# A change to a kernel

A Trainium2 kernel in raw Bass. Each change is traced through the code before it is run; then its result is given, and at the end why.

## The inputs

From the reference program:

~~~python
kernel_name = 'mk_cond_resid_d1_seqx_r2_7c2c72'
_drawn_inputs = setup_inputs
def setup_inputs(seed: int=0):
    np.random.seed(seed)
    _w = jnp.asarray
    def _rec_inputs():
        import jax
        import jax.numpy as jnp
        _rk = jax.random.key(seed)
        x = 7.22e-05 + 1 * jax.random.normal(jax.random.fold_in(_rk, 1), (32, 512, 512), jnp.float32)
        _lenS = 512 - jax.random.randint(jax.random.fold_in(_rk, 7), (32,), 0, max(1, 512 // 4) + 1, jnp.int32)
        _lenS2 = 512 - jax.random.randint(jax.random.fold_in(_rk, 8), (32,), 0, max(1, 512 // 4) + 1, jnp.int32)
        cond_512 = 0.0061147 + 1.02565 * jax.random.normal(jax.random.fold_in(_rk, 11), (32, 256), jnp.float32)
        return (x, cond_512)
    x, cond_512 = _rec_inputs()
    def _L0_cond_setup():
        import jax, jax.numpy as jnp
        import numpy as np
        import math
        HEAD_NUM = 16
        EPS = 1e-08
        def modulated_linear(x, s, aff_w, aff_b, w, b):
            style = s @ aff_w.T + aff_b
            w_mod = w[None, :, :] * style[:, None, :]
            demod = jax.lax.rsqrt(jnp.sum(w_mod * w_mod, axis=2) + EPS)
            w_mod = w_mod * demod[:, :, None]
            return jnp.einsum('bni,boi->bno', x, w_mod) + b
        key = jax.random.key(seed)
        ks = jax.random.split(key, 6)
        B, N, F, S = (8, 512, 512, 256)
        return {'x': jax.random.normal(ks[0], (B, N, F), dtype=jnp.float32), 's': jax.random.normal(ks[1], (B, S), dtype=jnp.float32), 'k_aff_w': jax.random.normal(ks[2], (F, S), dtype=jnp.float32) * 0.02, 'k_aff_b': jnp.ones((F,), dtype=jnp.float32), 'k_w': jax.random.normal(ks[3], (F, F), dtype=jnp.float32) * 0.02, 'k_b': jnp.zeros((F,), dtype=jnp.float32), 'o_aff_w': jax.random.normal(ks[4], (F, S), dtype=jnp.float32) * 0.02, 'o_aff_b': jnp.ones((F,), dtype=jnp.float32), 'o_w': jax.random.normal(ks[5], (F, F), dtype=jnp.float32) * 0.02, 'o_b': jnp.zeros((F,), dtype=jnp.float32)}
    _L0_cond_all = _L0_cond_setup()
    _L0_cond_in = {k: v for k, v in _L0_cond_all.items() if k in ('k_aff_w', 'k_aff_b', 'k_w', 'k_b', 'o_aff_w', 'o_aff_b', 'o_w', 'o_b')}
    del _L0_cond_all
    return {'x': x, 'cond_512': cond_512, 'L0_cond_k_aff_w': _L0_cond_in['k_aff_w'], 'L0_cond_k_aff_b': _L0_cond_in['k_aff_b'], 'L0_cond_k_w': _L0_cond_in['k_w'], 'L0_cond_k_b': _L0_cond_in['k_b'], 'L0_cond_o_aff_w': _L0_cond_in['o_aff_w'], 'L0_cond_o_aff_b': _L0_cond_in['o_aff_b'], 'L0_cond_o_w': _L0_cond_in['o_w'], 'L0_cond_o_b': _L0_cond_in['o_b']}
def setup_inputs(seed=0):
    import zlib
    import numpy as np
    out = dict(_drawn_inputs(seed))
    spreads = {'L0_cond_k_aff_b': (1.0, 0.2),
     'L0_cond_k_b': (0.0, 0.1),
     'L0_cond_o_aff_b': (1.0, 0.2),
     'L0_cond_o_b': (0.0, 0.1)}
    factors = {}
    for name, (base, spread) in spreads.items():
        noise = np.random.default_rng([zlib.crc32(name.encode()), seed]).standard_normal(out[name].shape)
        drawn = base * np.exp(spread * noise) if base else spread * noise
        out[name] = jnp.asarray(drawn.astype(out[name].dtype))
    for name, factor in factors.items():
        out[name] = (out[name] * factor).astype(out[name].dtype)
    return out
~~~

## The kernel

This version passes the check below.

~~~python
from contextlib import ExitStack
import concourse.bass as bass
from concourse import mybir
from concourse.alu_op_type import AluOpType as ALU
F32 = mybir.dt.float32
F32R = mybir.dt.float32r
ACT = mybir.ActivationFunctionType
AX_X = mybir.AxisListType.X
P = 128
B, N, F, S = 32, 512, 512, 256
H, D = 16, 32
C = F // P
HC = H // C
G = N // P
U = P // 8
Q = 4
SC = S // P
SLOTS = 4
SCALE = float(D) ** -0.5
EPS = 1e-8
DMA = 16
class Step:
    def __init__(self, lap, j, m=None):
        self.lap, self.j, self.m = lap, j, m
        self.t, self.k, self.sv, self.cd = (m is None or back <= m < B + back for back in range(4))
    def batch(self, back):
        return self.lap * SLOTS + (self.j - back)
    def times(self, per, back, more=0):
        return self.lap * (SLOTS * per) + (per * (self.j - back) + more)
    def first(self, steps):
        return self.m is not None and self.m < steps
def wait(eng, sem, value):
    if not isinstance(value, int) or value > 0:
        eng.wait_ge(sem, value)
def run_steps(eng, step, setup):
    for m in range(SLOTS):
        if m < len(setup):
            setup[m]()
        step(Step(m // SLOTS, m % SLOTS, m))
    with eng.Fori(1, B // SLOTS) as lap:
        for j in range(SLOTS):
            step(Step(lap, j))
    for m in range(B, B + 3):
        step(Step(m // SLOTS, m % SLOTS, m))
def build(nc, x, cond_t, k_aff_t, k_aff_b, k_w_t, k_b, o_aff_t, o_aff_b, o_w_t, o_b, ident_in, mask_in, out, demod_dram):
    x_v = x.rearrange("b (g p) i -> b p g i", p=P)
    out_v = out.rearrange("b (g p) o -> b g p o", p=P)
    with ExitStack() as ctx:
        def sb(name, shape, dtype=F32):
            return ctx.enter_context(nc.sbuf_tensor(name, shape, dtype))
        ident = sb("ident", [P, P])
        mask = sb("mask", [P, 32])
        wk = sb("wk", [P, 2, C, F], F32R)
        wo = sb("wo", [P, 2, C, F], F32R)
        o_bias = sb("o_bias", [P, F])
        k_bias = sb("k_bias", [P, C])
        factors = sb("factors", [P, B, 3 * C])
        cur = sb("cur", [P, SLOTS, 3 * C])
        demod_o = sb("demod_o", [P, F])
        xs = sb("xs", [P, SLOTS, G, F])
        xt = sb("xt", [P, 2, C, N], F32R)
        ks = sb("ks", [P, C, N])
        kt_in = sb("kt_in", [P, H, P])
        kt = sb("kt", [P, P, H])
        vs = sb("vs", [P, U, P])
        sm = sb("sm", [P, 2, 512])
        pr = sb("pr", [P, 2, 512])
        mx = sb("mx", [P, 2, U])
        den = sb("den", [P, 2, U])
        rden = sb("rden", [P, 2, U])
        pq = sb("pq", [P, 2, 512])
        pt = sb("pt", [P, G, U, P])
        ot = sb("ot", [P, H, P])
        oc = sb("oc", [P, C, N])
        os_ = sb("os_", [P, 2, C, N], F32R)
        yo = sb("yo", [P, 2, F])
        names = """style_in ident_in_sb wk_in rest_in wo_in demod_stored demod_row x_ready0 x_ready1 x_ready2 x_ready3 kt_landed
             oc_landed stored0 stored1 stored2 stored3
            style_k_ps var_k_ps style_o_ps var_o_ps wk_squared wo_squared wk_hi wo_hi wk_lo wo_lo
            root_k root_o link_k link_o zeroed
            xt_ps k_ps v_ps s_ps av_ps o_ps
            cur_style_k cur_demod_k cur_style_o kt_ready xt_hi xt_lo ks_ready vs_ready exp_ready ot_ready os_hi os_lo
            s_read max_ready shifted sum_ready inv_ready prob_ready turned pt_ready yo_ready
            x_bias_ready out_ready""".split()
        s = {name: ctx.enter_context(nc.semaphore(name)) for name in names}
        x_ready = [s[f"x_ready{j}"] for j in range(SLOTS)]
        stored = [s[f"stored{j}"] for j in range(SLOTS)]
        def bank_pair(name):
            return ctx.enter_context(nc.psum_tensor(name, [P, 2, 512], F32))
        ps_t = bank_pair("ps_t")
        ps_p = bank_pair("ps_p")
        ps_s = bank_pair("ps_s")
        ps_a = bank_pair("ps_a")
        stage_k = pt[:, :, :, :].rearrange("p g u f -> p (g u f)")
        wk_t = stage_k[:, 0:C * F].rearrange("p (c f) -> p c f", c=C)
        wk_sq = stage_k[:, C * F:2 * C * F].rearrange("p (c f) -> p c f", c=C)
        aff_k = stage_k[:, 2 * C * F:(2 * C + SC) * F].rearrange("p (k f) -> p k f", k=SC)
        wo_t = oc
        wo_sq = ot[:, :, :].rearrange("p h t -> p (h t)").rearrange("p (c f) -> p c f", c=C)
        aff_o = vs[:, :, :].rearrange("p u f -> p (u f)")[:, 0:SC * F].rearrange("p (k f) -> p k f", k=SC)
        var_o, tmp_o, inv_o = pr[0:B, 0, :], pr[0:B, 1, :], demod_o[0:B, :]
        small = yo[:, :, :].rearrange("p a f -> p (a f)")
        var_k, inv_k, tmp_k = (small[:, C * B * n:C * B * n + C * B] for n in range(3))
        style_sq = small[:, 3 * C * B:5 * C * B].rearrange("p (m c b) -> p m c b", m=2, c=C)
        cond = small[:, 5 * C * B:(5 * C + SC) * B].rearrange("p (c b) -> p c b", c=SC)
        aff_b = small[:, (5 * C + SC) * B:(5 * C + SC) * B + 2 * C].rearrange("p (m c) -> p m c", m=2)
        block = ctx.enter_context(nc.Block())
        @block.sync
        def _(sp):
            def early(value):
                if not isinstance(value, int):
                    sp.lower_val(value)
                return value
            def address(ap):
                early(ap.offset * 4)
                return ap
            def step(st):
                j = st.j
                if st.cd:
                    early(st.times(4, 3))
                    sp.wait_ge(s["ot_ready"], st.times(4, 3, 4))
                    wait(sp, s["os_hi"], st.times(4, 3))
                    wait(sp, s["os_lo"], st.times(4, 3))
                    for g in range(G):
                        for hh in range(HC):
                            sp.dma_start(oc[32 * hh:32 * hh + 32, :, P * g:P * g + P],
                                         ot[32 * g:32 * g + 32, hh:H:HC, :]).then_inc(s["oc_landed"], DMA)
                    row = address(demod_dram[st.batch(3), :].partition_broadcast(P))
                    wait(sp, s["yo_ready"], st.times(4, 3))
                    sp.dma_start(demod_o[:, :], row).then_inc(s["demod_row"], DMA)
                if st.t:
                    x_next = address(x_v[st.batch(0)])
                    if not st.first(SLOTS):
                        sp.wait_ge(stored[j], st.lap * (G * DMA))
                    sp.dma_start(xs[:, j, :, :], x_next).then_inc(x_ready[j], DMA)
                if st.k:
                    early(st.times(4, 1))
                    sp.wait_ge(s["ks_ready"], st.times(4, 1, 4))
                    wait(sp, s["kt_ready"], st.times(4, 1))
                    for hh in range(HC):
                        for g in range(G):
                            sp.dma_start(kt_in[32 * g:32 * g + 32, hh:H:HC, :],
                                         ks[32 * hh:32 * hh + 32, :, P * g:P * g + P]).then_inc(s["kt_landed"], DMA)
                if st.cd:
                    for g in range(G):
                        rows = address(out_v[st.batch(3), g])
                        sp.wait_ge(s["out_ready"], st.times(4, 3, g + 1))
                        sp.dma_start(rows, xs[:, (j - 3) % SLOTS, g, :]).then_inc(stored[(j - 3) % SLOTS], DMA)
            def load(pairs, sem):
                for src, dst in pairs:
                    sp.dma_start(dst, src).then_inc(s[sem], DMA)
            def setup_k():
                load(((cond_t.rearrange("(c p) b -> p c b", p=P), cond),
                      (k_aff_t.rearrange("(c p) i -> p c i", p=P), aff_k),
                      (k_aff_b, aff_b[:, 0, :])), "style_in")
                load(((k_w_t.rearrange("(c p) o -> p c o", p=P), wk_t),
                      (k_b, k_bias[:, :])), "wk_in")
                load(((ident_in, ident[:, :]),), "ident_in_sb")
            def setup_rest():
                load(((mask_in, mask[:, :]),
                      (o_b.partition_broadcast(P), o_bias[:, :])), "rest_in")
                load(((o_w_t.rearrange("(c p) o -> p c o", p=P), wo_t[:, :, :]),
                      (o_aff_t.rearrange("(c p) i -> p c i", p=P), aff_o),
                      (o_aff_b, aff_b[:, 1, :])), "wo_in")
            def store_demod():
                sp.wait_ge(s["link_o"], 7)
                sp.dma_start(demod_dram, inv_o).then_inc(s["demod_stored"], DMA)
                sp.wait_ge(s["demod_stored"], DMA)
            run_steps(sp, step, [setup_k, setup_rest, store_demod])
            for j in range(SLOTS):
                sp.wait_ge(stored[j], (B // SLOTS) * G * DMA)
        @block.tensor
        def _(pe):
            def attention_out(st, k):
                if k == 0:
                    pe.wait_ge(s["vs_ready"], st.times(4, 3, 4))
                    pe.wait_ge(s["pt_ready"], st.times(4, 3, 4))
                wait(pe, s["ot_ready"], st.times(4, 3, k - 1))
                for ul in range(4):
                    for g in range(G):
                        u = 4 * k + ul
                        last = nc.tensor.matmul(ps_a[32 * g:32 * g + 32, k % 2, P * ul:P * ul + P],
                                                vs[:, u, 32 * g:32 * g + 32], pt[:, g, u, :],
                                                start=True, stop=True)
                last.then_inc(s["av_ps"], 1)
            def v_rows(st, k):
                if k < 2 and (st.m is None or st.m <= B):
                    wait(pe, s["xt_lo"], st.times(4, 1, 3 + k))
                else:
                    wait(pe, s["vs_ready"], st.times(4, 2, k - 1))
                for ul in range(4):
                    u = 4 * k + ul
                    last = nc.tensor.transpose(ps_t[:, k % 2, P * ul:P * ul + P],
                                               kt[:, 8 * u:8 * u + 8, :].rearrange("p t h -> p (t h)"), ident[:, :])
                last.then_inc(s["v_ps"], 1)
            def scores_wait(st, g):
                if g == 0:
                    pe.wait_ge(s["kt_ready"], st.times(4, 2, 4))
                wait(pe, s["s_read"], st.times(4, 2, g - 1))
            def scores(st, g):
                for u in range(U):
                    for q in range(Q):
                        t = 8 * u + 2 * q
                        rows = kt[32 * g:32 * g + 32, t:t + 2, :].rearrange("p t h -> p (t h)")
                        last = nc.tensor.matmul(ps_s[32 * q:32 * q + 32, g % 2, 32 * u:32 * u + 32], rows, rows,
                                                start=True, stop=True)
                last.then_inc(s["s_ps"], 1)
            def x_transposes(st, c):
                if c == 0:
                    pe.wait_ge(x_ready[st.j], (st.lap + 1) * DMA)
                if c >= 2:
                    pe.wait_ge(s["xt_lo"], st.times(4, 0, c - 1))
                elif st.sv:
                    pe.wait_ge(s["vs_ready"], st.times(4, 2, 3 + c))
                else:
                    wait(pe, s["xt_lo"], st.times(4, 1, 3 + c))
                for g in range(G):
                    last = nc.tensor.transpose(ps_t[:, c % 2, P * g:P * g + P],
                                               xs[:, st.j, g, P * c:P * c + P], ident[:, :])
                last.then_inc(s["xt_ps"], 1)
            def product(bank, weight, w_cols, data, d_cols, weight_stationary, split_until=None):
                terms = [(a, b, i) for i in range(C) for a, b in ((0, 0), (0, 1), (1, 0))]
                for n, (a, b, i) in enumerate(terms):
                    w, d = weight[:, a, i, w_cols], data[:, b, i, d_cols]
                    if split_until and n % 3 == 0:
                        lo_ready, count = split_until
                        pe.wait_ge(lo_ready, count(i + 1))
                    stationary, moving = (w, d) if weight_stationary else (d, w)
                    last = nc.tensor.matmul(bank, stationary, moving, start=(n == 0), stop=(n == len(terms) - 1))
                return last
            def k_projection(st, c):
                if c >= 2:
                    pe.wait_ge(s["ks_ready"], st.times(4, 1, c - 1))
                elif st.first(4):
                    wait(pe, s["ks_ready"], st.times(4, 2, 3 + c))
                else:
                    pe.wait_ge(s["yo_ready"], st.times(4, 4, 3 + c))
                product(ps_p[:, c % 2, :], wk, slice(P * c, P * c + P), xt, slice(0, N), True,
                        (s["xt_lo"], lambda n: st.times(4, 1, n)) if c == 0 else None).then_inc(s["k_ps"], 1)
            def o_projection(st, g):
                if g < 2 and st.k:
                    pe.wait_ge(s["ks_ready"], st.times(4, 1, 3 + g))
                else:
                    wait(pe, s["yo_ready"], st.times(4, 3, g - 1))
                product(ps_p[:, g % 2, :], wo, slice(0, F), os_, slice(P * g, P * g + P), False,
                        (s["os_lo"], lambda n: st.times(4, 3, n)) if g == 0 else None).then_inc(s["o_ps"], 1)
            def step(st):
                if st.k:
                    k_projection(st, 0)
                if st.cd:
                    for k in range(4):
                        if st.sv and k == 3:
                            scores_wait(st, 0)
                        attention_out(st, k)
                elif st.sv:
                    scores_wait(st, 0)
                for g in range(4):
                    if st.sv:
                        scores(st, g)
                        if g < G - 1:
                            scores_wait(st, g + 1)
                        v_rows(st, g)
                    if st.k and g < C - 1:
                        k_projection(st, g + 1)
                for g in range(4):
                    if st.cd:
                        o_projection(st, g)
                    if st.t:
                        x_transposes(st, g)
            def styles(aff, bank, sem):
                for c in range(C):
                    for k in range(SC):
                        last = nc.tensor.matmul(bank[:, B * c:B * c + B], aff[:, k, P * c:P * c + P], cond[:, k, :],
                                                start=(k == 0), stop=(k == SC - 1))
                last.then_inc(s[sem], 1)
            def setup_k():
                pe.wait_ge(s["style_in"], 3 * DMA)
                styles(aff_k, ps_s[:, 0, :], "style_k_ps")
                pe.wait_ge(s["link_k"], 2)
                pe.wait_ge(s["wk_squared"], 1)
                for c in range(C):
                    for k in range(C):
                        last = nc.tensor.matmul(ps_s[:, 1, B * c:B * c + B], wk_sq[:, k, P * c:P * c + P],
                                                style_sq[:, 0, k, :], start=(k == 0), stop=(k == C - 1))
                last.then_inc(s["var_k_ps"], 1)
                pe.wait_ge(s["ident_in_sb"], DMA)
            def split_k():
                pe.wait_ge(s["wk_lo"], 1)
            def setup_o():
                pe.wait_ge(s["wo_in"], 3 * DMA)
                styles(aff_o, ps_a[:, 0, :], "style_o_ps")
                pe.wait_ge(s["link_o"], 2)
                pe.wait_ge(s["wo_squared"], 1)
                for k in range(C):
                    last = nc.tensor.matmul(ps_a[0:B, 1, :], style_sq[:, 1, k, :], wo_sq[:, k, :],
                                            start=(k == 0), stop=(k == C - 1))
                last.then_inc(s["var_o_ps"], 1)
                pe.wait_ge(s["wo_lo"], 1)
            run_steps(pe, step, [setup_k, split_k, setup_o])
        @block.scalar
        def _(act):
            def kt_rows(st, k):
                if k == 0:
                    act.wait_ge(s["kt_landed"], st.times(H * DMA, 2, H * DMA))
                    wait(act, s["s_ps"], st.times(4, 2))
                    wait(act, s["v_ps"], st.times(4, 2))
                nc.scalar.activation(kt[:, 32 * k:32 * k + 32, :],
                                     kt_in[:, :, 32 * k:32 * k + 32].rearrange("p h t -> p t h"),
                                     ACT.Copy).then_inc(s["kt_ready"], 1)
            def out_columns(st, k):
                if k == 0:
                    wait(act, s["oc_landed"], st.times(H * DMA, 3))
                act.wait_ge(s["av_ps"], st.times(4, 3, k + 1))
                nc.scalar.activation(ot[:, :, 32 * k:32 * k + 32],
                                     ps_a[:, k % 2, :].rearrange("p (t h) -> p h t", h=H),
                                     ACT.Copy).then_inc(s["ot_ready"], 1)
            def v_out(st, k):
                if k == 0:
                    wait(act, s["av_ps"], st.times(4, 2))
                act.wait_ge(s["v_ps"], st.times(4, 2, k + 1))
                nc.scalar.activation(vs[:, 4 * k:4 * k + 4, :], ps_t[:, k % 2, :].rearrange("p (u f) -> p u f", u=4),
                                     ACT.Copy).then_inc(s["vs_ready"], 1)
            def exps(st, g):
                act.wait_ge(s["shifted"], st.times(4, 2, g + 1))
                wait(act, s["turned"], st.times(4, 2, g - 1))
                nc.scalar.activation(pr[:, g % 2, :], sm[:, g % 2, :], ACT.Exp, scale=SCALE).then_inc(s["exp_ready"], 1)
            def spread(st, g):
                if g == 0:
                    wait(act, s["av_ps"], st.times(4, 2))
                act.wait_ge(s["turned"], st.times(4, 2, g + 1))
                for q in range(Q):
                    rows = slice(32 * q, 32 * q + 32)
                    last = nc.scalar.activation(pt[rows, g, :, 32 * q:32 * q + 32],
                                                pq[rows, g % 2, :].rearrange("p (u f) -> p u f", u=U), ACT.Copy)
                last.then_inc(s["pt_ready"], 1)
            def k_out(st, c):
                if c == 0:
                    act.wait_ge(s["cur_demod_k"], st.times(1, 1, 1))
                    wait(act, s["kt_landed"], st.times(H * DMA, 1))
                act.wait_ge(s["k_ps"], st.times(4, 1, c + 1))
                slot = (st.j - 1) % SLOTS
                nc.scalar.activation(ks[:, c, :], ps_p[:, c % 2, :], ACT.Identity, bias=k_bias[:, c:c + 1],
                                     scale=cur[:, slot, C + c:C + c + 1]).then_inc(s["ks_ready"], 1)
            def os_high(st, c):
                if c == 0:
                    act.wait_ge(s["cur_style_o"], st.times(1, 3, 1))
                    act.wait_ge(s["oc_landed"], st.times(H * DMA, 3, H * DMA))
                    wait(act, s["o_ps"], st.times(4, 3))
                slot = (st.j - 3) % SLOTS
                nc.scalar.activation(os_[:, 0, c, :], oc[:, c, :], ACT.Copy,
                                     scale=cur[:, slot, 2 * C + c:2 * C + c + 1]).then_inc(s["os_hi"], 1)
            def x_high(st, c):
                if c == 0:
                    act.wait_ge(s["cur_style_k"], st.times(1, 0, 1))
                    wait(act, s["k_ps"], st.times(4, 0))
                act.wait_ge(s["xt_ps"], st.times(4, 0, c + 1))
                nc.scalar.activation(xt[:, 0, c, :], ps_t[:, c % 2, :], ACT.Copy,
                                     scale=cur[:, st.j, c:c + 1]).then_inc(s["xt_hi"], 1)
            def current(st, back, sem):
                cols = {"cur_style_k": 0, "cur_demod_k": C, "cur_style_o": 2 * C}[sem]
                nc.scalar.activation(cur[:, (st.j - back) % SLOTS, cols:cols + C],
                                     factors[:, st.batch(back), cols:cols + C], ACT.Copy).then_inc(s[sem], 1)
            def step(st):
                if st.t:
                    current(st, 0, "cur_style_k")
                if st.k:
                    current(st, 1, "cur_demod_k")
                if st.cd:
                    current(st, 3, "cur_style_o")
                if st.sv:
                    kt_rows(st, 0)
                for k in range(4):
                    if st.sv and k < 3:
                        kt_rows(st, k + 1)
                for k in range(4):
                    if st.cd:
                        out_columns(st, k)
                if st.k:
                    k_out(st, 0)
                for g in range(4):
                    if st.sv:
                        v_out(st, g)
                        exps(st, g)
                    if st.cd and g == 2:
                        for c in range(C):
                            os_high(st, c)
                    if st.k and g < C - 1:
                        k_out(st, g + 1)
                    if st.sv and 0 < g < 3:
                        spread(st, g - 1)
                if st.t:
                    x_high(st, 0)
                    if not st.cd:
                        x_high(st, 1)
                if st.sv:
                    spread(st, 2)
                if st.t:
                    if st.cd:
                        x_high(st, 1)
                    x_high(st, 2)
                if st.sv:
                    spread(st, 3)
                if st.t:
                    x_high(st, 3)
            def setup_k():
                act.wait_ge(s["wk_in"], 2 * DMA)
                nc.scalar.activation(wk_sq, wk_t, ACT.Square).then_inc(s["wk_squared"], 1)
                nc.scalar.activation(wk[:, 0, :, :], wk_t, ACT.Copy).then_inc(s["wk_hi"], 1)
                act.wait_ge(s["link_k"], 3)
                nc.scalar.activation(tmp_k, var_k, ACT.Sqrt).then_inc(s["root_k"], 1)
            def demod_k_ready():
                act.wait_ge(s["link_k"], 8)
            def setup_o():
                act.wait_ge(s["wo_in"], 3 * DMA)
                nc.scalar.activation(wo_sq, wo_t[:, :, :], ACT.Square).then_inc(s["wo_squared"], 1)
                nc.scalar.activation(wo[:, 0, :, :], wo_t[:, :, :], ACT.Copy).then_inc(s["wo_hi"], 1)
                act.wait_ge(s["link_o"], 3)
                nc.scalar.activation(tmp_o, var_o, ACT.Sqrt).then_inc(s["root_o"], 1)
                act.wait_ge(s["zeroed"], 1)
            run_steps(act, step, [setup_k, demod_k_ready, setup_o])
        @block.vector
        def _(dve):
            def scores_in(st, g):
                r = g % 2
                blocks = sm[:, r, :].rearrange("p (u f) -> p u f", u=U)
                dve.wait_ge(s["s_ps"], st.times(4, 2, g + 1))
                wait(dve, s["exp_ready"], st.times(4, 2, g - 1))
                nc.vector.tensor_tensor(blocks, ps_s[:, r, :].rearrange("p (u f) -> p u f", u=U),
                                        mask[:, :].unsqueeze(1).to_broadcast([P, U, 32]), ALU.add).then_inc(s["s_read"], 1)
                dve.wait_ge(s["s_read"], st.times(4, 2, g + 1))
                nc.vector.tensor_reduce(mx[:, r, :], blocks, AX_X, ALU.max).then_inc(s["max_ready"], 1)
            def probabilities(st, g):
                r = g % 2
                blocks = pr[:, r, :].rearrange("p (u f) -> p u f", u=U)
                dve.wait_ge(s["exp_ready"], st.times(4, 2, g + 1))
                nc.vector.tensor_reduce(den[:, r, :], blocks, AX_X, ALU.add).then_inc(s["sum_ready"], 1)
                dve.wait_ge(s["sum_ready"], st.times(4, 2, g + 1))
                nc.vector.reciprocal(rden[:, r, :], den[:, r, :]).then_inc(s["inv_ready"], 1)
                dve.wait_ge(s["inv_ready"], st.times(4, 2, g + 1))
                nc.vector.tensor_tensor(blocks, blocks, rden[:, r, :].unsqueeze(2).to_broadcast([P, U, 32]),
                                        ALU.mult).then_inc(s["prob_ready"], 1)
                dve.wait_ge(s["prob_ready"], st.times(4, 2, g + 1))
                wait(dve, s["pt_ready"], st.times(4, 2, g - 1))
                nc.vector.transpose(pq[:, r, :], pr[:, r, :]).then_inc(s["turned"], 1)
            def os_low(st, c):
                slot = (st.j - 3) % SLOTS
                dve.wait_ge(s["os_hi"], st.times(4, 3, c + 1))
                nc.vector.scalar_tensor_tensor(
                    out=os_[:, 1, c, :], in0=oc[:, c, :], scalar=cur[:, slot, 2 * C + c:2 * C + c + 1],
                    in1=os_[:, 0, c, :].bitcast(F32), op0=ALU.mult, op1=ALU.subtract).then_inc(s["os_lo"], 1)
            def demodulated(st, g):
                if g == 0:
                    dve.wait_ge(s["demod_row"], st.times(DMA, 3, DMA))
                wait(dve, s["out_ready"], st.times(4, 3, g - 1))
                dve.wait_ge(s["o_ps"], st.times(4, 3, g + 1))
                nc.vector.tensor_tensor(yo[:, g % 2, :], ps_p[:, g % 2, :], demod_o[:, :], ALU.mult).then_inc(s["yo_ready"], 1)
            def x_low(st, c):
                dve.wait_ge(s["xt_hi"], st.times(4, 0, c + 1))
                nc.vector.scalar_tensor_tensor(out=xt[:, 1, c, :], in0=ps_t[:, c % 2, :], scalar=cur[:, st.j, c:c + 1],
                                               in1=xt[:, 0, c, :].bitcast(F32), op0=ALU.mult,
                                               op1=ALU.subtract).then_inc(s["xt_lo"], 1)
            def step(st):
                if st.sv:
                    scores_in(st, 0)
                    scores_in(st, 1)
                    probabilities(st, 0)
                    scores_in(st, 2)
                    probabilities(st, 1)
                if st.cd:
                    for c in range(C):
                        os_low(st, c)
                if st.sv:
                    scores_in(st, 3)
                if st.t and not st.cd:
                    x_low(st, 0)
                if st.sv:
                    probabilities(st, 2)
                if st.cd:
                    demodulated(st, 0)
                    if st.t:
                        x_low(st, 0)
                    demodulated(st, 1)
                elif st.t:
                    x_low(st, 1)
                if st.sv:
                    probabilities(st, 3)
                if st.t and st.cd:
                    x_low(st, 1)
                if st.cd:
                    demodulated(st, 2)
                if st.t:
                    x_low(st, 2)
                    x_low(st, 3)
                if st.cd:
                    demodulated(st, 3)
            def style(m, bank, sem):
                dst = factors[:, :, 2 * m * C:(2 * m + 1) * C].rearrange("p b c -> p c b")
                nc.vector.tensor_tensor(dst, bank[:, 0:C * B].rearrange("p (c b) -> p c b", c=C),
                                        aff_b[:, m, :].unsqueeze(2).to_broadcast([P, C, B]), ALU.add).then_inc(s[sem], 1)
                dve.wait_ge(s[sem], 1)
                nc.vector.tensor_tensor(style_sq[:, m, :, :], dst, dst, ALU.mult).then_inc(s[sem], 1)
            def inverse_root(var, inv, tmp, sem, root):
                dve.wait_ge(s[root], 1)
                nc.vector.reciprocal(inv, tmp).then_inc(s[sem], 1)
                dve.wait_ge(s[sem], 4)
                nc.vector.tensor_tensor(tmp, inv, inv, ALU.mult).then_inc(s[sem], 1)
                dve.wait_ge(s[sem], 5)
                nc.vector.scalar_tensor_tensor(out=tmp, in0=tmp, scalar=-0.5, in1=var,
                                               op0=ALU.mult, op1=ALU.mult).then_inc(s[sem], 1)
                dve.wait_ge(s[sem], 6)
                nc.vector.scalar_tensor_tensor(out=inv, in0=tmp, scalar=1.5, in1=inv,
                                               op0=ALU.add, op1=ALU.mult).then_inc(s[sem], 1)
            def setup_k():
                dve.wait_ge(s["style_k_ps"], 1)
                style(0, ps_s[:, 0, :], "link_k")
                dve.wait_ge(s["wk_hi"], 1)
                nc.vector.tensor_tensor(wk[:, 1, :, :], wk_t, wk[:, 0, :, :].bitcast(F32),
                                        ALU.subtract).then_inc(s["wk_lo"], 1)
                dve.wait_ge(s["var_k_ps"], 1)
                nc.vector.tensor_scalar(var_k, ps_s[:, 1, 0:C * B], EPS, None, ALU.add).then_inc(s["link_k"], 1)
                inverse_root(var_k, inv_k, tmp_k, "link_k", "root_k")
                dve.wait_ge(s["link_k"], 7)
                nc.vector.tensor_copy(factors[:, :, C:2 * C].rearrange("p b c -> p c b"),
                                      inv_k.rearrange("p (c b) -> p c b", c=C)).then_inc(s["link_k"], 1)
            def setup_o():
                dve.wait_ge(s["style_o_ps"], 1)
                style(1, ps_a[:, 0, :], "link_o")
                dve.wait_ge(s["wo_hi"], 1)
                nc.vector.tensor_tensor(wo[:, 1, :, :], wo_t[:, :, :], wo[:, 0, :, :].bitcast(F32),
                                        ALU.subtract).then_inc(s["wo_lo"], 1)
                dve.wait_ge(s["var_o_ps"], 1)
                nc.vector.tensor_scalar(var_o, ps_a[0:B, 1, :], EPS, None, ALU.add).then_inc(s["link_o"], 1)
                inverse_root(var_o, inv_o, tmp_o, "link_o", "root_o")
                dve.wait_ge(s["rest_in"], 2 * DMA)
            run_steps(dve, step, [setup_k, lambda: None, setup_o])
        @block.gpsimd
        def _(pool):
            def shift(st, g):
                r = g % 2
                blocks = sm[:, r, :].rearrange("p (u f) -> p u f", u=U)
                pool.wait_ge(s["max_ready"], st.times(4, 2, g + 1))
                nc.gpsimd.tensor_tensor(blocks, blocks, mx[:, r, :].unsqueeze(2).to_broadcast([P, U, 32]),
                                        ALU.subtract).then_inc(s["shifted"], 1)
            def step(st):
                if st.sv:
                    for g in range(G):
                        shift(st, g)
                if st.cd:
                    for g in range(G):
                        if g == 0:
                            pool.wait_ge(s["x_bias_ready"], st.times(1, 3, 1))
                        pool.wait_ge(s["yo_ready"], st.times(4, 3, g + 1))
                        rows = xs[:, (st.j - 3) % SLOTS, g, :]
                        nc.gpsimd.tensor_tensor(rows, rows, yo[:, g % 2, :], ALU.add).then_inc(s["out_ready"], 1)
                if st.t:
                    pool.wait_ge(s["xt_ps"], st.times(4, 0, 4))
                    rows = xs[:, st.j, :, :]
                    nc.gpsimd.tensor_tensor(rows, rows, o_bias[:, :].unsqueeze(1).to_broadcast([P, G, F]),
                                            ALU.add).then_inc(s["x_bias_ready"], 1)
            def setup_bias():
                pool.wait_ge(s["rest_in"], 2 * DMA)
            def setup_zeros():
                pool.wait_ge(s["wk_lo"], 1)
                pool.wait_ge(s["var_k_ps"], 1)
                nc.gpsimd.memset(pt[:, :, :, :], 0.0).then_inc(s["zeroed"], 1)
            run_steps(pool, step, [setup_bias, setup_zeros])
def kernel(x, cond_512, L0_cond_k_aff_w, L0_cond_k_aff_b, L0_cond_k_w, L0_cond_k_b,
           L0_cond_o_aff_w, L0_cond_o_aff_b, L0_cond_o_w, L0_cond_o_b):
    import numpy as np
    import concourse.bacc as bacc
    from concourse.bass_utils import run_bass_kernel_spmd
    def columns(v):
        return np.ascontiguousarray(np.asarray(v).reshape(C, P).T)
    token = np.arange(P)[:, None] % 32 // H
    arrays = {
        "x": np.ascontiguousarray(x),
        "cond_t": np.ascontiguousarray(np.asarray(cond_512).T),
        "k_aff_t": np.ascontiguousarray(np.asarray(L0_cond_k_aff_w).T),
        "k_aff_b": columns(L0_cond_k_aff_b),
        "k_w_t": np.ascontiguousarray(np.asarray(L0_cond_k_w).T),
        "k_b": columns(L0_cond_k_b),
        "o_aff_t": np.ascontiguousarray(np.asarray(L0_cond_o_aff_w).T),
        "o_aff_b": columns(L0_cond_o_aff_b),
        "o_w_t": np.ascontiguousarray(np.asarray(L0_cond_o_w).T),
        "o_b": np.ascontiguousarray(L0_cond_o_b),
        "ident": np.eye(P, dtype=np.float32),
        "mask": np.where(token == np.arange(32)[None, :] // H, 0.0, -1e30).astype(np.float32),
    }
    nc = bacc.Bacc("TRN2", target_bir_lowering=False, num_devices=1)
    args = [nc.dram_tensor(f"in_{name}", a.shape, F32, kind="ExternalInput").ap() for name, a in arrays.items()]
    out = nc.dram_tensor("out", (B, N, F), F32, kind="ExternalOutput").ap()
    demod_dram = nc.dram_tensor("demod_dram", (B, F), F32, kind="Internal").ap()
    build(nc, *args, out, demod_dram)
    got = run_bass_kernel_spmd(nc, [{f"in_{k}": a for k, a in arrays.items()}], core_ids=[0])
    return got.results[0]["out"]
~~~

## The check

Each version is built for the chip and then run in the instruction-level simulator with its race detector on. The run must end, and the outputs must be finite and agree with the reference within bounds. A version can fail by a data race, a semaphore race, a deadlock, NaN or inf, wrong values, a read of memory that it has not written, or a refusal by the build. The simulator fills memory that was never written with NaN and refuses most reads of bytes that still belong to an earlier tile.

## Change 1, to the kernel above

~~~diff
--- before.py
+++ after.py
@@ -367,19 +367,22 @@
                     current(st, 1, "cur_demod_k")
                 if st.cd:
                     current(st, 3, "cur_style_o")
-                if st.sv:
-                    kt_rows(st, 0)
-                for k in range(4):
-                    if st.sv and k < 3:
-                        kt_rows(st, k + 1)
-                for k in range(4):
-                    if st.cd:
+                if st.k and st.sv:
+                    for k in range(4):
+                        kt_rows(st, k)
+                if st.cd:
+                    for k in range(4):
                         out_columns(st, k)
+                if st.sv and not st.k:
+                    for k in range(4):
+                        kt_rows(st, k)
                 if st.k:
                     k_out(st, 0)
                 for g in range(4):
                     if st.sv:
                         v_out(st, g)
+                        if st.t and not st.cd and g == 3:
+                            x_high(st, 0)
                         exps(st, g)
                     if st.cd and g == 2:
                         for c in range(C):
@@ -389,7 +392,8 @@
                     if st.sv and 0 < g < 3:
                         spread(st, g - 1)
                 if st.t:
-                    x_high(st, 0)
+                    if st.cd or not st.sv:
+                        x_high(st, 0)
                     if not st.cd:
                         x_high(st, 1)
                 if st.sv:
~~~

### Trace

1. The diff by hunk, all in the scalar queue's `step`.
 - Hunk 1a: the `kt_rows` block now has the guard `if st.k and st.sv` and runs all four before `out_columns`. It touches `kt`, `kt_in` and `kt_ready`.
 - Hunk 1b: `out_columns` sits under `if st.cd`. It touches `ot`, `ps_a`, `av_ps` and `ot_ready`.
 - Hunk 1c: a second `kt_rows` block under `if st.sv and not st.k` stands after `out_columns`.
 - Hunk 1d: with `st.t and not st.cd and g == 3`, `x_high(st, 0)` goes between `v_out(st, 3)` and `exps(st, 3)`. It touches `xt[:, 0, 0]`, `ps_t` bank 0 and `xt_hi`.
 - Hunk 2: the old `x_high(st, 0)` place gets the guard `if st.cd or not st.sv`.

2. Which steps have which flags. `back <= m < B + back` with B = 32 gives t for m 0..31, k for 1..32, sv for 2..33, cd for 3..34. With `m is None`, in the `Fori` laps, all four are true. So `sv and not k` holds only at m = 33, which `run_steps` reaches through `range(B, B + 3)`. `t and sv and not cd` holds only at m = 2.

3. Is each `x_high(st, 0)` issued exactly once? At m = 0 and 1, sv is false, so the guard `st.cd or not st.sv` admits it. At m = 2 it is issued inside the g loop, and the later guard is false. At m = 3 and in the laps cd is true, so the later place issues it and the earlier one does not. For m 32..34 t is false. The `xt_hi` count stays at four per batch, in column order, since `x_high(st, 1)` still follows.

4. Does the moved `x_high(st, 0)` at m = 2 stall? It waits for `cur_style_k` >= 3, issued at the top of the same step, for `k_ps` >= `times(4, 0)` = 8, and for `xt_ps` >= 9. The eighth `k_ps` is `k_projection(st, 3)` of batch 1, issued after `v_rows(st, 2)`. That projection needs `ks_ready` >= 4·1+2 = 6, from `k_out(st, 1)`, which the scalar queue issues in g = 0. The ninth `xt_ps` is `x_transposes(st, 0)`, after `scores(st, 3)` and `v_rows(st, 3)`.

5. What those need: `scores_wait(st, 3)` wants `s_read` >= 2, from `scores_in(st, 1)` on the vector queue, which precedes any `probabilities`. `v_rows(st, 3)` wants `vs_ready` >= 2, and `x_transposes(st, 0)` wants `vs_ready` >= 3, from `v_out(st, 2)`, already issued. None of them depends on `exps(st, 3)`. On the vector side `x_low(st, 0)` comes after `scores_in(st, 3)`, which waits for `exp_ready` >= 2, from `exps(st, 1)`. There is no cycle at m = 2.

6. Memory at m = 2: does `x_high(st, 0)` overwrite `xt` still being read? `wait(act, s["k_ps"], st.times(4, 0))` covers all four projections of batch 1. Does it read `ps_t` bank 0 while the tensor queue writes there? `x_transposes(st, 2)`, the next user of bank 0, waits for `xt_lo` >= 9, which `x_low(st, 0)` raises after `xt_hi` >= 9. `x_transposes(st, 1)` writes bank 1 after `vs_ready` >= 4, when `v_out(st, 3)` is done. Both ends are ordered.

7. Steps 2..32 and the laps in hunk 1: for them k and sv are both true, so four `kt_rows` go before any `out_columns`. The old code did the same: `kt_rows(st, 0)`, then 1..3 in the first loop, then the columns. The queue is identical there. At m = 34 only `out_columns` runs, also as before.

8. Step m = 33 is `Step(8, 1, 33)`: t false, k false, sv true, cd true. The scalar queue now issues `current(st, 3, "cur_style_o")`, then `out_columns(st, 0..3)`, then `kt_rows(st, 0..3)`. Formerly the rows came first. The question is whether the tensor queue needs the rows before it produces what the columns wait for.

9. Tensor queue at m = 33: `st.k` is false, so `step` starts in `if st.cd`, with the loop `for k in range(4)`. It contains `if st.sv and k == 3: scores_wait(st, 0)`, and only then `attention_out(st, k)`. So `attention_out(st, 0)`, 1 and 2 are issued, then `pe.wait_ge(s["kt_ready"], st.times(4, 2, 4))`. The value is 8·16 + 4·(1−2) + 4 = 128.

10. How high is `kt_ready` by then? `kt_rows` ran at m = 2..32, 31 steps of four, so 124. The remaining four are the `kt_rows` of m = 33, the only other place that increments it.

11. Scalar queue at m = 33: `out_columns(st, k)` waits for `av_ps` >= `times(4, 3, k + 1)` = 128 − 8 + k + 1 = 121, 122, 123, 124. `av_ps` stood at 120 after m = 32 (batches 0..29). The first three `attention_out` raise it to 123; their own `ot_ready` waits, 119, 120 and 121, are met by earlier columns and by `out_columns(st, 0)`. So `out_columns(st, 3)` waits for 124, which only `attention_out(st, 3)` raises.

12. The closure: the tensor queue stands at `kt_ready` >= 128 in front of `attention_out(st, 3)`. The scalar queue stands at `av_ps` >= 124 in front of `kt_rows(st, 0)`. Each queue issues in program order; the Trainium skill's PSUM page says that the scalar queue is strict FIFO and that matmuls start and complete in program order. Neither wait can be passed by a later instruction, and no third engine increments either semaphore. The wait is circular on every schedule.

13. Could the rest of m = 33 rescue it? The sync queue in cd waits for `ot_ready` >= 124, which needs `out_columns(st, 3)`. The vector queue waits for `s_ps`, which follows the tensor wait. The gpsimd queue waits for `max_ready`. All are downstream of the cycle.

14. Weighing: hunks 1d and 2 are ordered, and the laps through m = 32 keep their queue order, so no earlier race or wrong read is found. The finding is the m = 33 cycle, certain and independent of timing. The forecast is that the run proceeds through the laps and m = 32, then stops with the tensor and scalar queues waiting on each other.

Verdict before the run: it deadlocks (chance of passing: 2 in 100).

### Result

The version deadlocked.

~~~text
DeadlockException: Deadlock detected!
simulate(): machine quiescent with 10 timeline(s) still parked — deadlock:
  Core 0: PE waits for ACT, ACT waits for PE.
  The program has branches, so an instruction said to be still to come may never run.
  Core 0: PE is stuck at I-4107 (EventSemaphore, just before kernel.py:182): kt_ready (Sem141) is 124 and must be >= 128. ACT I-5394 (Activation, kernel.py:307) would add 1, but comes 2 instructions after I-5390, where ACT is stuck; 3 more instructions would add to it.
  Core 0: ACT is stuck at I-5390 (Activation, kernel.py:314): av_ps (Sem136) is 123 and must be >= 124. PE I-4123 (Matmult, kernel.py:182) would add 1, but comes 16 instructions after I-4107, where PE is stuck; 4 more instructions would add to it.
  Core 0: PL is stuck at I-6442 (TensorTensor, kernel.py:546): max_ready (Sem151) is 124 and must be >= 125. DVE I-6156 (TensorReduce, kernel.py:435) would add 1, but comes 2 instructions after I-6153, where DVE is stuck; 3 more instructions would add to it.
  Core 0: DVE is stuck at I-6153 (EventSemaphore, just before kernel.py:432): s_ps (Sem135) is 124 and must be >= 125. PE I-4187 (Matmult, kernel.py:205) would add 1, but comes
~~~

## Trying a fix

Steps 9 to 12 found this: PE holds at `kt_ready` 124 of 128 before `attention_out(st, 3)`, ACT at `av_ps` 123 of 124 before `kt_rows`. Moving PE's wait behind `attention_out(st, 3)` at m = 33 keeps the new column-first order; that matmul group reads no `kt`.

~~~diff
--- before.py
+++ after.py
@@ -250,8 +250,8 @@
                 if st.cd:
                     for k in range(4):
-                        if st.sv and k == 3:
+                        if st.k and st.sv and k == 3:
                             scores_wait(st, 0)
                         attention_out(st, k)
-                elif st.sv:
+                if st.sv and not (st.k and st.cd):
                     scores_wait(st, 0)
                 for g in range(4):
~~~

At m = 33 `attention_out(st, 3)` now needs only `ot_ready` >= 122, so `av_ps` reaches 124, the columns finish and `kt_rows` raises `kt_ready` to 128 before `scores(st, 0)`. At m = 2 and in the laps the wait keeps its place. The new risk is an order that the early wait gave by accident, but `v_out` waits for `av_ps` >= 124 before it rewrites `vs`. A hidden fault at m = 34 looks unlikely. Chance of passing: 93 in 100.

The patched version passed the check.

The run confirms that all four column copies can precede the rows at m = 33; the patched version was not run on a chip. The patch cures the fault: the tensor wait moves behind `attention_out(st, 3)` and still precedes `scores(st, 0)`. It gives up no part of the change. Putting the four `kt_rows` back ahead of `out_columns` would also break the cycle, but would undo that hunk.

## Why change 1 failed

The deciding rule comes from the code's waits and the Trainium skill's PSUM page: the scalar queue is strict FIFO and matmuls run in program order, so a wait also holds back everything behind it. Before the change all `kt_rows` preceded every `out_columns`, and their own waits rest on work of m = 32, so the tensor queue's early wait was always met. A chip would hang too (not run).

The trace in hindsight. The forecast was right. Steps 9 to 12 decided it, and they hold. Step 13's vector and gpsimd waits are confirmed as followers. Step 14's forecast that the run passes m = 32 agrees with the message. The moved `x_high(st, 0)` of steps 4 to 6 is also in the patched version, so the simulator accepts that order. No second fault appeared.

To carry over. When two blocks on one engine's queue are reordered, work out which steps take the new order (under a flag it may be one edge step only), and check for them whether another queue waits for the later block before it issues what the earlier block still needs.
